# Longer head section with a zone of width 8, the SBUF reuse (gate tile) that makes room for it, and the relation scratch moved into `lone`

A Trainium2 kernel in raw Bass, reviewed for correctness before it was run.

## The reference

~~~python
import numpy as np
import jax
import jax.numpy as jnp
def _softmax(x, axis=-1):
    return jax.nn.softmax(x, axis=axis)
def _gelu(x):
    return jax.nn.gelu(x, approximate=True)
def _silu(x):
    return jax.nn.silu(x)
def _sigmoid(x):
    return jax.nn.sigmoid(x)
def _layernorm(x, axis=-1, eps=1e-05):
    m = jnp.mean(x, axis=axis, keepdims=True)
    v = jnp.var(x, axis=axis, keepdims=True)
    return (x - m) / jnp.sqrt(v + eps)
def _scatter_add(tgt, idx, src, axis=0):
    return tgt.at[idx].add(src)
def _segment_sum(src, seg, n):
    return jax.ops.segment_sum(src, seg, n)
kernel_name = 'mk_gnn_ffn_d1_gnn_r8_f9ee32'
def setup_inputs(seed: int=0):
    np.random.seed(seed)
    _w = jnp.asarray
    def _rec_inputs():
        import jax
        import jax.numpy as jnp
        _gk = jax.random.key(seed)
        x = -0.0003713 + 1 * jax.random.normal(jax.random.fold_in(_gk, 1), (6250, 256), jnp.float32)
        src = jax.random.randint(jax.random.fold_in(_gk, 2), (200000,), 0, 6250, jnp.int32)
        dst = jnp.minimum((6250 * jax.random.uniform(jax.random.fold_in(_gk, 3), (200000,)) ** 2.0).astype(jnp.int32), 49999)
        _o = jnp.argsort(dst, stable=True)
        src = src[_o]
        dst = dst[_o]
        edge_type_16 = jax.random.randint(jax.random.fold_in(_gk, 12), (200000,), 0, 16, jnp.int32)
        return (x, src, dst, edge_type_16)
    x, src, dst, edge_type_16 = _rec_inputs()
    def _L0_gnn_setup():
        import jax, jax.numpy as jnp
        import numpy as np
        N_NODES = 6250
        N_EDGES = 100000
        HDIM = 256
        NUMRELS = 16
        def _gru_cell(x, h, w_ih, w_hh, b_ih, b_hh):
            gi = x @ w_ih.T + b_ih
            gh = h @ w_hh.T + b_hh
            i_r, i_z, i_n = jnp.split(gi, 3, axis=-1)
            h_r, h_z, h_n = jnp.split(gh, 3, axis=-1)
            r = jax.nn.sigmoid(i_r + h_r)
            z = jax.nn.sigmoid(i_z + h_z)
            n = jnp.tanh(i_n + r * h_n)
            return (1.0 - z) * n + z * h
        key = jax.random.key(seed)
        ks = jax.random.split(key, 9)
        h = jax.random.normal(ks[0], (N_NODES, HDIM), dtype=jnp.float32)
        relvectors = jax.random.normal(ks[1], (NUMRELS, HDIM), dtype=jnp.float32)
        s = 1.0 / np.sqrt(HDIM)
        w_ih = jax.random.uniform(ks[2], (3 * HDIM, HDIM), minval=-s, maxval=s, dtype=jnp.float32)
        w_hh = jax.random.uniform(ks[3], (3 * HDIM, HDIM), minval=-s, maxval=s, dtype=jnp.float32)
        b_ih = jax.random.uniform(ks[4], (3 * HDIM,), minval=-s, maxval=s, dtype=jnp.float32)
        b_hh = jax.random.uniform(ks[5], (3 * HDIM,), minval=-s, maxval=s, dtype=jnp.float32)
        edge_src = jax.random.randint(ks[6], (N_EDGES,), 0, N_NODES, dtype=jnp.int32)
        edge_dst = jax.random.randint(ks[7], (N_EDGES,), 0, N_NODES, dtype=jnp.int32)
        edge_rel = jax.random.randint(ks[8], (N_EDGES,), 0, NUMRELS, dtype=jnp.int32)
        return {'h': h, 'relvectors': relvectors, 'w_ih': w_ih, 'w_hh': w_hh, 'b_ih': b_ih, 'b_hh': b_hh, 'edge_src': edge_src, 'edge_dst': edge_dst, 'edge_rel': edge_rel}
    _L0_gnn_all = _L0_gnn_setup()
    _L0_gnn_in = {k: v for k, v in _L0_gnn_all.items() if k in ('relvectors', 'w_ih', 'w_hh', 'b_ih', 'b_hh')}
    del _L0_gnn_all
    def _L0_ffn_setup():
        import jax, jax.numpy as jnp
        import numpy as np
        B, S, D, E, H, K = (4, 512, 256, 8, 512, 2)
        key = jax.random.key(seed)
        ks = jax.random.split(key, 6)
        x = jax.random.normal(ks[0], (B, S, D), jnp.float32)
        Wg = jax.random.normal(ks[1], (D, E), jnp.float32) * 0.02
        bg = jnp.zeros((E,), jnp.float32)
        W1 = jax.random.normal(ks[2], (E, D, H), jnp.float32) * 0.02
        b1 = jnp.zeros((E, H), jnp.float32)
        W2 = jax.random.normal(ks[3], (E, H, D), jnp.float32) * 0.02
        b2 = jnp.zeros((E, D), jnp.float32)
        return {'x': x, 'Wg': Wg, 'bg': bg, 'W1': W1, 'b1': b1, 'W2': W2, 'b2': b2}
    _L0_ffn_all = _L0_ffn_setup()
    _L0_ffn_in = {k: v for k, v in _L0_ffn_all.items() if k in ('Wg', 'bg', 'W1', 'b1', 'W2', 'b2')}
    del _L0_ffn_all
    return {'x': x, 'src': src, 'dst': dst, 'edge_type_16': edge_type_16, 'L0_gnn_relvectors': _L0_gnn_in['relvectors'], 'L0_gnn_w_ih': _L0_gnn_in['w_ih'], 'L0_gnn_w_hh': _L0_gnn_in['w_hh'], 'L0_gnn_b_ih': _L0_gnn_in['b_ih'], 'L0_gnn_b_hh': _L0_gnn_in['b_hh'], 'L0_ffn_Wg': _L0_ffn_in['Wg'], 'L0_ffn_bg': _L0_ffn_in['bg'], 'L0_ffn_W1': _L0_ffn_in['W1'], 'L0_ffn_b1': _L0_ffn_in['b1'], 'L0_ffn_W2': _L0_ffn_in['W2'], 'L0_ffn_b2': _L0_ffn_in['b2']}
def reference(x, src, dst, edge_type_16, L0_gnn_relvectors, L0_gnn_w_ih, L0_gnn_w_hh, L0_gnn_b_ih, L0_gnn_b_hh, L0_ffn_Wg, L0_ffn_bg, L0_ffn_W1, L0_ffn_b1, L0_ffn_W2, L0_ffn_b2):
    import jax
    import jax.numpy as jnp
    def _L0_gnn_ref(h, relvectors, w_ih, w_hh, b_ih, b_hh, edge_src, edge_dst, edge_rel):
        import jax, jax.numpy as jnp
        import numpy as np
        N_NODES = 6250
        N_EDGES = 100000
        HDIM = 256
        NUMRELS = 16
        def _gru_cell(x, h, w_ih, w_hh, b_ih, b_hh):
            gi = x @ w_ih.T + b_ih
            gh = h @ w_hh.T + b_hh
            i_r, i_z, i_n = jnp.split(gi, 3, axis=-1)
            h_r, h_z, h_n = jnp.split(gh, 3, axis=-1)
            r = jax.nn.sigmoid(i_r + h_r)
            z = jax.nn.sigmoid(i_z + h_z)
            n = jnp.tanh(i_n + r * h_n)
            return (1.0 - z) * n + z * h
        msg = h[edge_src] + relvectors[edge_rel]
        red = jax.ops.segment_sum(msg, edge_dst, num_segments=h.shape[0])
        return _gru_cell(red, h, w_ih, w_hh, b_ih, b_hh)
    def _L0_ffn_ref(x, Wg, bg, W1, b1, W2, b2):
        import jax, jax.numpy as jnp
        import numpy as np
        B, S, D, E, H, K = (4, 512, 256, 8, 512, 2)
        Bv, Sv, Dv = x.shape
        gate_scores = x @ Wg + bg
        _, idx = jax.lax.top_k(gate_scores, K)
        mask = jax.nn.one_hot(idx, E, dtype=x.dtype).sum(axis=-2)
        xf = x.reshape(-1, Dv)
        mf = mask.reshape(-1, E)
        h = jax.nn.gelu(jnp.einsum('td,edh->teh', xf, W1) + b1[None], approximate=False)
        y = jnp.einsum('teh,ehd->ted', h, W2) + b2[None]
        out = jnp.einsum('ted,te->td', y, mf)
        return out.reshape(Bv, Sv, Dv)
    x = x + _L0_gnn_ref(_layernorm(x, axis=-1), L0_gnn_relvectors, L0_gnn_w_ih, L0_gnn_w_hh, L0_gnn_b_ih, L0_gnn_b_hh, src, dst, edge_type_16)
    x = x + _L0_ffn_ref(_layernorm(x, axis=-1)[None], L0_ffn_Wg, L0_ffn_bg, L0_ffn_W1, L0_ffn_b1, L0_ffn_W2, L0_ffn_b2)[0]
    return x
_drawn_inputs = setup_inputs
def setup_inputs(seed=0):
    import zlib
    import numpy as np
    out = dict(_drawn_inputs(seed))
    spreads = {'L0_ffn_bg': (0.0, 0.1), 'L0_ffn_b1': (0.0, 0.374), 'L0_ffn_b2': (0.0, 0.1)}
    factors = {'L0_gnn_b_ih': 6.475, 'L0_gnn_b_hh': 7.141}
    for name, (base, spread) in spreads.items():
        noise = np.random.default_rng([zlib.crc32(name.encode()), seed]).standard_normal(out[name].shape)
        drawn = base * np.exp(spread * noise) if base else spread * noise
        out[name] = jnp.asarray(drawn.astype(out[name].dtype))
    for name, factor in factors.items():
        out[name] = (out[name] * factor).astype(out[name].dtype)
    return out
~~~

## The kernel before

This version passed the check below.

Parts that the change does not touch are left out, as marked.

~~~python
from contextlib import ExitStack
from math import ceil, floor, sqrt
import numpy as np
import concourse.bass as bass
from concourse import mybir
F32 = mybir.dt.float32
BF16 = mybir.dt.bfloat16
F16 = mybir.dt.float16
F32R = mybir.dt.float32r
I32 = mybir.dt.int32
I16 = mybir.dt.int16
U8 = mybir.dt.uint8
U32 = mybir.dt.uint32
ALU = mybir.AluOpType
ACT = mybir.ActivationFunctionType
AX = mybir.AxisListType.X
ds = bass.ds
N, D, E, R = 6250, 256, 200000, 16
NE, H = 8, 512
KT = D // 128
HS = H // 128
EPS = 1e-5
UP = 2048.0
DOWN = 1.0 / UP
BIG = 1.0e6
CH = 128
GC = 4
GE = GC * CH
GROUPS = 392
RT = -(-GROUPS // 128)
WIN = 48
STEP_G = 2
SC = STEP_G * GC
PARTS = 3
PD = 2 * D
HEAD = 210
NS = (GROUPS - HEAD) // STEP_G
RING_S = 2
RING_G = RING_S * STEP_G
IDXR = 8
LEAD = 4
STEPS = GROUPS // STEP_G
HI = 49
HIS = HI + 1
ZONES = [(0, 32, 4, 4, 32), (32, 60, 2, 4, 28), (60, 100, 2, 6, 20), (100, 150, 1, 5, 25), (150, 192, 1, 6, 21),
         (192, HEAD, 1, 7, 18)]
WIDTHS = sorted({z[3] for z in ZONES})
AWX = WIDTHS[-1]
FULL = SC * R + 128 - R
GMAX = max(z[4] for z in ZONES)
IOTA = HI * AWX
MERGE = 256
ROWS_IN = 3
BUFS = 10
SUB = 125
T = 2 * SUB
TILES = N // T
LN_ROWS = 48
LN_J = 8
LN_CH = LN_ROWS // LN_J
LN_REST = N - 128 * LN_ROWS
XB = 4
HALVES = 2 * NS
FREE_FROM = HALVES - 28
SPACE = 6
PIECES = 3
SLACK = 2000
BOUNDARY = int(N * (GE * HEAD / E) ** 2) // T
LIVE = 3 * T
LAPS = (N - 1) // LIVE
BANDS = 5
BT = TILES // BANDS
TB = 256
RS = 6528
BLOCKS = (2 * N + NE * (TB - 1)) // TB
XR = 6
PADS = TB
WCH = 1024
WJOBS = 16
def edge_groups():
    out = []
    for first, end, k, aw, _ in reversed(ZONES):
        out += [(row, c, k, aw) for row in range(end - 1, first - 1, -1) for c in range(GC - k, -1, -k)]
    return out
def edge_batches():
    out, at = [], 0
    for first, end, k, aw, size in reversed(ZONES):
        n = (end - first) * GC // k
        assert n % size == 0 and size * aw <= 128 and first % 2 == 0
        out += [(at + m * size, size, aw) for m in range(n // size)]
        at += n
    return out
GROUPED = edge_groups()
BATCHED = edge_batches()
BATCHES = len(BATCHED)
BATCH_OF = [b for b, (_, size, _) in enumerate(BATCHED) for _ in range(size)]
LAST_OF = [first + size - 1 for first, size, _ in BATCHED]
def node_at(edge):
    return N * (min(max(edge, 0), E) / E) ** 2
def merge_start(b):
    return int(node_at(GE * GROUPED[LAST_OF[b]][0] - SLACK))
HEADC = max(T * (BOUNDARY + 1), max(merge_start(b) for b in range(BATCHES)) + MERGE)
RING0 = HEADC
ACOLS = HEADC + LIVE + WIN
assert HEAD % 2 == 0
def edges_to(t):
    p = sqrt(T * t / N)
    return E * p, 6 * sqrt(E * p * (1 - p)) + 100
def plan():
    cost = np.cumsum([k * 0.5 + 0.09 * aw for _, _, k, aw in GROUPED])
    half = [int((c - 1e-9) / cost[-1] * FREE_FROM) for c in cost]
    piece_at, added_at = {}, []
    for b in range(BATCHES):
        first = half[LAST_OF[b]] + 1
        end = half[BATCHED[b + 2][0]] if b + 2 < BATCHES else first + 4
        assert end > first
        for n in range(end - first):
            piece_at[first + n] = (b, n, end - first)
        added_at.append(end + 4)
    ready = []
    for t in range(TILES):
        at = 0
        if t >= BOUNDARY:
            row = GROUPS if t == TILES - 1 else min(GROUPS, ceil(sum(edges_to(t + 1)) / GE))
            at = max(at, row - HEAD + 1)
        if t <= BOUNDARY:
            row = max(0, floor((edges_to(t)[0] - edges_to(t)[1]) / GE))
            last = max(n for n, g in enumerate(GROUPED) if g[0] >= row)
            at = max(at, added_at[BATCH_OF[last]] + 1)
        ready.append(at)
    order, begin, h, left = [], [], WJOBS, list(range(TILES))
    while left:
        can = [t for t in left if ready[t] <= h + 2]
        if can and (not begin or h >= begin[-1] + SPACE):
            tail = [t for t in can if t >= BOUNDARY]
            t = min(tail) if tail else max(can)
            order.append(t)
            begin.append(h)
            left.remove(t)
        h += 1
    return half, piece_at, added_at, order, begin
HALF_OF, PIECE_AT, ADDED_AT, ORDER, BEGIN = plan()
READ = [h + 2 for h in BEGIN]
ENDS = max(BEGIN[-1] + 14, HALVES + 4)
def band_runs():
    bands = []
    for b in range(BANDS):
        runs = []
        for t in sorted(ORDER[b * BT:b * BT + BT]):
            if runs and t == runs[-1][0] + runs[-1][1]:
                runs[-1][1] += 1
            else:
                runs.append([t, 1])
        bands.append([[t, n, -(-n * T // WIN)] for t, n in runs])
    most = max(sum(w for _, _, w in runs) for runs in bands)
    for runs in bands:
        runs[-1][2] += most - sum(w for _, _, w in runs)
    return bands, most
RUNS, BW = band_runs()
assert BW * WIN <= ACOLS
def band_column(i):
    at = 0
    for t, n, w in RUNS[i // BT]:
        if t <= ORDER[i] < t + n:
            return at + T * (ORDER[i] - t)
        at += w * WIN
FREE_TILE = min(i for i in range(TILES) if BEGIN[i] > ADDED_AT[-1])
def groups_of(h):
    return [g for g in range(len(GROUPED)) if HALF_OF[g] == h]
def bursts_of(h):
    out = []
    for g in groups_of(h):
        if out and len(out[-1]) == 1 and GROUPED[g][2] < GC and GROUPED[out[-1][0]][2] < GC:
            out[-1].append(g)
        else:
            out.append([g])
    return out
def stage_of(h, offset):
    return [i for i in range(TILES) if BEGIN[i] + offset == h]
def limits():
    lo, hi = np.zeros(RT * 128), np.full(RT * 128, 4.0 * N)
    for row in range(HEAD, GROUPS):
        read = [t for t, h in zip(ORDER, READ) if h < row - HEAD + 2 and t >= BOUNDARY]
        lo[row] = T * (max(read) + 1) if read else T * BOUNDARY
        hi[row] = T * min([t for t in range(BOUNDARY, TILES) if t not in read], default=TILES) + LIVE - WIN
# ... lines 186 to 192 left out
NCOL = 7 * RT + LAPS + 2 + BATCHES
NROWC = 128
def shape_constants():
    ident = np.eye(128, dtype=np.float32)
    ramp = np.tile(np.concatenate([np.arange(WIN), np.arange(R), np.zeros(128 * len(WIDTHS))]).astype(np.float32), (128, 1))
    for n, aw in enumerate(WIDTHS):
        ramp[:, WIN + R + 128 * n:WIN + R + 128 * (n + 1)] = np.arange(128)[None, :] // aw == np.arange(128)[:, None]
    iota = np.tile(np.concatenate([np.arange(IOTA), [0], np.repeat(np.arange(128), 2)]).astype(np.float16), (128, 1))
    row = np.arange(RT * 128)
    lo, hi = limits()
    tail = row >= HEAD
    chunks, less = np.full(RT * 128, 4), np.full(RT * 128, WIN - 1)
    for first, end, k, aw, _ in ZONES:
# ... lines 206 to 209 left out
    cols += [np.tile(np.float32(LIVE) * np.arange(1, LAPS + 1, dtype=np.float32), (128, 1))]
# ... lines 211 to 216 left out
    pad = np.zeros((128, 2, D + 1), np.int32)
    pad[:, :, D] = N + np.arange(128)[:, None] + 128 * np.arange(2)[None, :]
    assert cols.shape[1] == NCOL
    cols = np.concatenate([cols, np.tile(rows, (128, 1)), pad.reshape(128, -1).view(np.float32)], axis=1)
    return ident, ramp, np.ascontiguousarray(cols), np.concatenate([iota, tri], axis=1)
def gnn_ffn_kernel(nc, x, src, dst, etype, rel, w_ih, w_hh, b_ih, b_hh, Wg, bg, W1, b1, W2, b2,
                   c_ident, c_ramp, c_cols, c_half, out):
    h_dram = nc.dram_tensor("h_table", [N, PD], F16).ap()
    w_dram = nc.dram_tensor("w_parts", [NE, 128, 4 * WCH], F16).ap()
    base_dram = nc.dram_tensor("base_table", [RT * 128 * GC], I32).ap()
    xs_dram = nc.dram_tensor("expert_rows", [NE * RS + TB, D + 1], F32).ap()
    out_dram = nc.dram_tensor("out_rows", [N + PADS, D], F32).ap()
    with ExitStack() as ctx:
        def sb(name, shape, dt=F32):
            return ctx.enter_context(nc.sbuf_tensor(name, shape, dt))
        def sem(name):
            return ctx.enter_context(nc.semaphore(name))
        ident = sb("ident", [128, 128])
        ident16 = sb("ident16", [128, 128], F16)
        ramp = sb("ramp", [128, WIN + R])
        iota = sb("iota", [128, IOTA + 1 + 256], F16)
        twice = iota[:, IOTA + 1:IOTA + 257].rearrange("p (i t) -> p i t", t=2)
        cols = sb("cols", [128, NCOL])
        lo_lim, hi_lim, w_less, is_two, is_four, lap_row, off_row = [cols[:, n * RT:(n + 1) * RT] for n in range(7)]
        laps = cols[:, 7 * RT:7 * RT + LAPS]
        tok = cols[:, 7 * RT + LAPS:7 * RT + LAPS + 2]
        slot_less = cols[:, 7 * RT + LAPS + 2:NCOL]
        tri = sb("tri", [128, 256], F16)
        rowc = sb("rowc", [128, NROWC])
        rels = sb("rels", [128, PARTS, D], BF16)
        wg = sb("wg", [128, KT, NE])
        wg3 = sb("wg3", [128, KT, PARTS, NE], BF16)
        wg_rest = sb("wg_rest", [128, KT, NE])
        bgb = sb("bgb", [128, 2 * NE])
        bias = sb("bias", [128, 44])
        half_rz = sb("half_rz", [128, 4])
        b1c = bias[:, 0:32].rearrange("p (e s) -> p e s", e=NE)
        bihc = bias[:, 32:38]
        bhhc = bias[:, 38:44]
        wmax = sb("wmax", [128, WJOBS])
        wtops = sb("wtops", [128, 3])
        wtop = sb("wtop", [3, 1])
        ones3 = sb("ones3", [3, 128])
        wdiag = sb("wdiag", [3, 3])
        wpow = sb("wpow", [128, 3])
        gbound = sb("gbound", [128, 4])
        scales = sb("scales", [128, 5])
        s1_up, z_down, g_up, s2_up, y_down = [scales[:, n:n + 1] for n in range(5)]
        zero = sb("zero", [128, 1])
        src_t = sb("src_t", [128, GROUPS * GC], I16)
        dst_t = sb("dst_t", [128, GROUPS * GC], I16)
        typ_t = sb("typ_t", [128, GROUPS * GC], U8)
        base_i = sb("base_i", [1, GROUPS - HEAD], I32)
        group_i = sb("group_i", [GMAX, BATCHES], I32)
        group_f = sb("group_f", [GMAX, BATCHES])
        slot_at = sb("slot_at", [128, BATCHES])
        place = sb("place", [128, RT, GC], I32)
        vsum = sb("vsum", [128, 1])
        ok = sb("ok", [128, 1])
        flag = sb("flag", [1, 1], I32)
        carry = sb("carry", [128, NE])
        st = sb("st", [128, LN_J, 6])
        mv = sb("mv", [128, 2, LN_J, 2])
        var = sb("var", [128, 2, LN_J])
        std = sb("std", [128, 2, LN_J])
        rstd = sb("rstd", [128, 2, LN_J])
        nmr = sb("nmr", [128, 2, LN_J])
        idx = sb("idx", [128, IDXR, SC], I32)
        onehot = sb("onehot", [128, 2, SC, WIN], F16)
        onetype = sb("onetype", [128, 2, FULL], F16)
        cts = sb("cts", [128, STEP_G * WIN], F16)
        ramp_w = sb("ramp_w", [128, WIN])
        with ExitStack() as third:
            def late(name, shape, dt=F32):
                return third.enter_context(nc.sbuf_tensor(name, shape, dt))
            w_all = late("w_all", [128, NE, 4 * WCH], F16)
            late("w_gap", [128, (HI * PD + 2 * HIS * 128 - NE * 4 * WCH) // 2])
            late("w_gap2", [128, 4 * WCH])
            xrows = late("xrows", [128, XR, 2, D + 1])
            gT = late("gT", [128, 2, HS, TB])
            gh = late("gh", [128, 2, HS, TB], F16)
            gl = late("gl", [128, 2, HS, TB], F16)
            xh = late("xh", [128, 2, KT, TB], F16)
            xl = late("xl", [128, 2, KT, TB], F16)
            yo = late("yo", [128, 2, 2, D])
            b2bc = late("b2bc", [128, NE, D])
            b1cur = late("b1cur", [128, 2, HS])
            le = late("le", [1, BLOCKS, NE])
            len_ = late("len", [1, BLOCKS, NE])
            brow = late("brow", [1, 8, BLOCKS])
            firsts = late("firsts", [1, 2 * BLOCKS], I32)
            brow_i = late("brow_i", [1, 2 * BLOCKS], I32)
            tab = late("tab", [1, 2 * BLOCKS], I32)
            nb = late("nb", [1, 8 * NE])
            nb_i = late("nb_i", [1, 2 * NE], I32)
        with ExitStack() as first:
            def early(name, shape, dt=F32):
                return first.enter_context(nc.sbuf_tensor(name, shape, dt))
            early("h_place", [128, HI * PD], F16)
            nat = early("nat", [128, 3, RT, GE])
            tmin = early("tmin", [128, GE])
            wnat = early("wnat", [128, 2, 6, D])
            ones = early("ones", [128, 128])
            bias_rows = early("bias_rows", [44, 128])
            early("xc_gap", [128, (HI * PD + 2 * HIS * 128 + RING_G * GC * PD) // 2 - HI * PD // 2 - 3 * RT * GE - GE - 12 * D - 256])
            xc = early("xc", [128, XB, LN_J, D])
            lap_is = early("lap_is", [128, RT * GC, LAPS])
            lap = early("lap", [128, RT, GC])
            viol = early("viol", [128, 3, RT * GC])
            cmax = early("cmax", [128, RT, GC])
            cmin = early("cmin", [128, RT, GC])
            max2 = early("max2", [128, RT, 2])
            max4 = early("max4", [128, RT])
            base4 = early("base4", [128, RT, GC])
        hs = sb("hs", [128, HI, PD], F16)
        amat = sb("amat", [128, 2, HIS, 128], F16)
        ring = sb("ring", [128, RING_G, GC, PD], F16)
        h_in = sb("h_in", [SUB, 2, PD], F16)
        h_h = sb("h_h", [128, KT, T], F32R)
        h_l = sb("h_l", [128, KT, T], F32R)
        red_h = sb("red_h", [128, KT, T], F32R)
        red_l = sb("red_l", [128, KT, T], F32R)
        rT = sb("rT", [128, KT, T])
        zT = sb("zT", [128, KT, T])
        oT = sb("oT", [128, KT, T])
        x1 = sb("x1", [SUB, 2, D])
        xrow = sb("xrow", [SUB, 2, 2, D + 1])
        x2h = sb("x2h", [128, KT, T], F16)
        x2l = sb("x2l", [128, KT, T], F16)
        raw = sb("raw", [128, WCH])
        parts = sb("parts", [128, 2, WCH], F16)
        scores = sb("scores", [SUB, 2, NE])
        top = sb("top", [SUB, 2, 8])
        topi = sb("topi", [SUB, 2, 8], U32)
        topf = sb("topf", [SUB, 2, 8])
        m12 = sb("m12", [SUB, 2, 2, NE])
        mask = sb("mask", [SUB, 2, NE], F16)
        pos = sb("pos", [SUB, 2, NE])
        prod = sb("prod", [SUB, 2, 2, NE])
        slot_f = sb("slot_f", [SUB, 4])
        slots = sb("slots", [SUB, 2, 4], I32)
        with ExitStack() as keys:
            slo_i = keys.enter_context(nc.sbuf_tensor("slo_i", [128, HEAD * GC], I16))
        lone = sb("lone", [128, ROWS_IN, 2 * 2 * 128], F16)
        cone = sb("cone", [128, BUFS, IOTA], F16)
        wone = sb("wone", [128, 2, SC, AWX], F16)
        tone = sb("tone", [128, 2, FULL], F16)
        slo = sb("slo", [128, HEAD * GC], F16)
        comb = sb("comb", [128, HEAD * GC])
        acc = sb("acc", [128, KT, ACOLS])
        with ExitStack() as early:
            to_slots = early.enter_context(nc.sbuf_tensor("to_slots", [GMAX, len(WIDTHS), 128], F32))
        s_h = sb("s_h", [128, D], F32R)
        s_l = sb("s_l", [128, D], F32R)
        mergem = sb("mergem", [128, MERGE], F32R)
        wih_h = sb("wih_h", [128, KT, 3 * D], F32R)
        wih_l = sb("wih_l", [128, KT, 3 * D], F32R)
        whh_h = sb("whh_h", [128, KT, 3 * D], F32R)
        whh_l = sb("whh_l", [128, KT, 3 * D], F32R)
        pads = c_cols[:, NCOL + NROWC:].rearrange("p (j q) -> p j q", j=2)
        nat_i = nat[:, :, :, :].bitcast(I32)
        rel_raw, rel_rest = comb[0:R, 0:D], slo[0:R, 0:2 * D].bitcast(F32)
        P = [ctx.enter_context(nc.psum_tensor(f"P{b}", [128, 512], F32)) for b in range(8)]
        names = """
            s_const s_ones s_pads s_wnat s_weights s_rel s_ln_var s_ln_std s_ln_coef s_ln_h s_part1 s_rest1 s_natf
            s_viol s_violb s_natd s_base s_based s_tr s_dst_out s_tr_out s_flag s_bias s_zero s_small s_init
            s_head
            idx_ready onehots counts_done cts_ready agg_done acc_added
            a_ready a_used a_windows a_group a_moved a_cons a_high a_low a_merged a_added s_groups s_slots
            g_idx g_type g_onehot g_counts g_cts g_agg g_half g_added g_ramp
            h_loaded x_loaded x_stored h_trans hT_ready h_l_ready red_ready hn_done hn_ready r_done r_ready rhn_ready
            z_done z_ready in_done pre_n n_ready gru_ready gru_trans x1_ready var_ready std_ready x2n_ready x2_trans
            x2h_ready x2l_ready scores_done mask_ready ranks_done slots_ready
            raw_loaded w_maxed w_tops w_trans w_diag w_spread w_scales w_high w_low w_stored w_loaded
            head_free tab_ready late_loaded
            tx_done xh_ready xl_ready w1_ready l1_done gelu_done g_high g_low l2_done y_out firsts_ready
            out_written dve_chain late_chain
        """.split()
        (s_const, s_ones, s_pads, s_wnat, s_weights, s_rel, s_ln_var, s_ln_std, s_ln_coef, s_ln_h, s_part1, s_rest1, s_natf,
         s_viol, s_violb, s_natd, s_base, s_based, s_tr, s_dst_out, s_tr_out, s_flag, s_bias, s_zero, s_small, s_init,
         s_head,
         idx_ready, onehots, counts_done, cts_ready, agg_done, acc_added,
         a_ready, a_used, a_windows, a_group, a_moved, a_cons, a_high, a_low, a_merged, a_added, s_groups, s_slots,
         g_idx, g_type, g_onehot, g_counts, g_cts, g_agg, g_half, g_added, g_ramp,
         h_loaded, x_loaded, x_stored, h_trans, hT_ready, h_l_ready, red_ready, hn_done, hn_ready, r_done, r_ready, rhn_ready,
         z_done, z_ready, in_done, pre_n, n_ready, gru_ready, gru_trans, x1_ready, var_ready, std_ready, x2n_ready, x2_trans,
         x2h_ready, x2l_ready, scores_done, mask_ready, ranks_done, slots_ready,
         raw_loaded, w_maxed, w_tops, w_trans, w_diag, w_spread, w_scales, w_high, w_low, w_stored, w_loaded,
         head_free, tab_ready, late_loaded,
         tx_done, xh_ready, xl_ready, w1_ready, l1_done, gelu_done, g_high, g_low, l2_done, y_out, firsts_ready,
         out_written, dve_chain, late_chain) = [sem(n) for n in names]
        s_nat = [sem(f"s_nat{n}") for n in range(3)]
        s_xc = [sem(f"s_xc{c}") for c in range(XB)]
        s_hst = [sem(f"s_hst{c}") for c in range(LN_CH + 1)]
        gathered = [sem(f"gathered{r}") for r in range(RING_G)]
        scattered = [sem(f"scattered{n}") for n in range(2)]
        x_in = [sem(f"x_in{n}") for n in range(XR)]
        y_added = [sem(f"y_added{n}") for n in range(2)]
        def table_whole(eng):
            for c in range(LN_CH + 1):
                eng.wait_ge(s_hst[c], 16)
        def types_of(buf, k):
            return buf[:, k, 0:SC * R].rearrange("p (s r) -> p s r", r=R)
        def types_full(buf, k, j):
            return buf[:, k, j * R:j * R + 128]
        def chunk_pairs(buf, row, size):
            return buf[:, (HEAD - 1 - row) % ROWS_IN, 0:4 * size].rearrange("p (m i t) -> p m i t", m=2, t=2)
        def chunk_rows(c):
            return (128, LN_J) if c < LN_CH else (LN_REST, 1)
        def paths(eng, fast, general):
            eng.wait_ge(s_flag, 1)
            bad = eng.value_load(flag[0:1, 0:1], min_val=0, max_val=4 * RT * GC * 128)
            with eng.If(bad < 1):
                fast()
            with eng.Else():
                general()
            eng.end_ifs()
        def zone_batches():
            at = 0
            for first, end, k, aw, size in ZONES:
                n = (end - first) * GC // (k * size)
                yield first, end, k, aw, size, slice(at, at + n)
                at += n
        def in_tail(t):
            return RING0 + (T * t) % LIVE
        def pass1_at(h):
            return h - 3 if 3 <= h <= WJOBS + 2 else None
        block = ctx.enter_context(nc.Block())
        @block.sync
        def _(sp):
            def load_chunk(c):
                if c < LN_CH:
                    rows = x[c * LN_J * 128:(c + 1) * LN_J * 128, :].rearrange("(j p) d -> p j d", p=128)
                    sp.dma_start(xc[:, c % XB, :, :], rows).then_inc(s_xc[c % XB], 16)
                else:
                    sp.dma_start(xc[0:LN_REST, c % XB, 0, :], x[128 * LN_ROWS:N, :]).then_inc(s_xc[c % XB], 16)
            load_chunk(0)
            load_chunk(1)
            sp.dma_start(to_slots[:, :, :], c_ramp[0:GMAX, WIN + R:].rearrange("p (w s) -> p w s", s=128)).then_inc(s_const, 16)
            for to, a in ((ident, c_ident), (ramp, c_ramp[:, 0:WIN + R]), (iota, c_half[:, 0:IOTA + 257]), (cols, c_cols[:, 0:NCOL])):
                sp.dma_start(to[:, :], a).then_inc(s_const, 16)
            rows = RT - 1
            whole = E // GE - rows * 128
            left = E - (rows * 128 + whole) * GE
            for n, a in enumerate((dst, src, etype)):
                sp.dma_start(nat_i[:, n, 0:rows, :],
                             a[0:rows * 128 * GE].rearrange("(r p e) -> p r e", p=128, e=GE)).then_inc(s_nat[n], 16)
                if n == 0:
                    sp.wait_ge(s_pads, 1)
                at = rows * 128 * GE
                sp.dma_start(nat_i[0:whole, n, rows, :],
                             a[at:at + whole * GE].rearrange("(p e) -> p e", e=GE)).then_inc(s_nat[n], 16)
                at += whole * GE
                sp.dma_start(nat_i[whole:whole + 1, n, rows, 0:left],
                             a[at:at + left].rearrange("(p e) -> p e", p=1)).then_inc(s_nat[n], 16)
                if n < 2:
                    load_chunk(n + 2)
            for n, w in enumerate((w_ih, w_hh)):
                sp.dma_start(wnat[:, n, :, :], w.rearrange("(m p) d -> p m d", p=128)).then_inc(s_wnat, 16)
            sp.dma_start(bias_rows[0:32, :], b1.rearrange("e (s p) -> (e s) p", p=128)).then_inc(s_wnat, 16)
            sp.dma_start(bias_rows[32:38, :], b_ih.rearrange("(m p) -> m p", p=128)).then_inc(s_wnat, 16)
            sp.dma_start(bias_rows[38:44, :], b_hh.rearrange("(m p) -> m p", p=128)).then_inc(s_wnat, 16)
            sp.dma_start(rel_raw, rel).then_inc(s_rel, 16)
            sp.dma_start(wg[:, :, :], Wg.rearrange("(k p) e -> p k e", p=128)).then_inc(s_weights, 16)
            for j in range(2):
                sp.dma_start(bgb[:, j * NE:(j + 1) * NE], bg.rearrange("(a e) -> a e", a=1).to_broadcast([128, NE])).then_inc(s_weights, 16)
            for to, a in ((tri, c_half[:, IOTA + 257:IOTA + 513]), (rowc, c_cols[:, NCOL:NCOL + NROWC])):
                sp.dma_start(to[:, :], a).then_inc(s_weights, 16)
            for c in range(LN_CH + 1):
                sp.wait_ge(s_rest1, c + 1)
                if c + XB <= LN_CH:
                    load_chunk(c + XB)
                if c < LN_CH:
                    rows_ = h_dram[c * LN_J * 128:(c + 1) * LN_J * 128, :].rearrange("(j p) q -> p j q", p=128)
                    sp.dma_start(rows_, hs[:, c * LN_J:(c + 1) * LN_J, :]).then_inc(s_hst[c], 16)
                else:
                    sp.dma_start(h_dram[128 * LN_ROWS:N, :], hs[0:LN_REST, HI - 1, :]).then_inc(s_hst[c], 16)
            sp.wait_ge(s_base, 1)
            sp.dma_start(base_dram.rearrange("(r p c) -> p r c", r=RT, p=128), place[:, :, :]).then_inc(s_based, 16)
            sp.wait_ge(s_based, 16)
            for first, end, k, aw, size, c in zone_batches():
                zone = base_dram[GC * first:GC * end].rearrange("(c g k) -> g c k", g=size, k=k)
                sp.dma_start(group_i[0:size, c].unsqueeze(2), zone[:, :, 0:1], allow_slow_non_contiguous=True).then_inc(s_groups, 16)
            tail = base_dram.rearrange("(n k) -> n k", k=GC)[HEAD:GROUPS, 0:1]
            sp.dma_start(base_i[0:1, :], tail.rearrange("n k -> k n"), allow_slow_non_contiguous=True).then_inc(s_groups, 16)
            table_whole(sp)
# ... lines 503 to 569 left out
        def _(pool):
# ... lines 571 to 604 left out
            def general():
                for b in range(BANDS):
                    with pool.Fori(0, STEPS // RING_S) as q:
                        pool.wait_ge(g_idx, q + (b * (STEPS // RING_S) + 1))
                        pool.nop(nofuse=True)
# ... lines 610 to 631 left out
        def _(act):
# ... lines 633 to 702 left out
            def gate_z(i):
                act.wait_ge(z_done, i + 1)
                for m in range(KT):
                    ins = nc.scalar.activation(zT[:, m, :], P[6][:, m * T:(m + 1) * T], ACT.Tanh, bias=half_rz[:, 2 + m:3 + m], scale=0.5)
                ins.then_inc(z_ready, 1)
            def gate_n(i):
# ... lines 709 to 754 left out
            def general():
                act.wait_ge(s_small, 1)
                for b in range(BANDS):
                    with act.Fori(0, STEPS * BW) as v:
                        act.wait_ge(g_counts, v + (b * (STEPS * BW) + 1))
                        nc.scalar.activation(cts[:, :], P[0][:, 256:256 + STEP_G * WIN], ACT.Copy).then_inc(g_cts, 1)
# ... lines 761 to 798 left out
        def _(dve):
# ... lines 800 to 886 left out
            def small_weights():
                dve.wait_ge(s_rel, 16)
                link(nc.vector.tensor_scalar(rel_rest, rel_raw, UP, None, ALU.mult))
                for part in range(PARTS):
                    link(nc.vector.tensor_copy(rels[0:R, part, :], rel_rest))
                    if part + 1 < PARTS:
                        link(nc.vector.tensor_tensor(rel_rest, rel_rest, rels[0:R, part, :], ALU.subtract))
                dve.wait_ge(s_weights, 16 * 5)
                link(nc.vector.tensor_copy(wg3[:, :, 0, :], wg[:, :, :]))
# ... lines 896 to 940 left out
            def lay_indices(n):
                col = (HEAD + STEP_G * n) * GC
                nc.vector.tensor_copy(idx[:, n % IDXR, :], src_t[:, col:col + SC]).then_inc(idx_ready, 1)
            def build(n):
                col = (HEAD + STEP_G * n) * GC
                nc.vector.tensor_tensor(onehot[:, n % 2, :, :],
                                        dst_t[:, col:col + SC].unsqueeze(2).to_broadcast([128, SC, WIN]),
# ... lines 948 to 965 left out
            def head_keys():
                n = HEAD * GC
                link(nc.vector.tensor_scalar(slo_i[:, :], src_t[:, 0:n], 127, None, ALU.bitwise_and))
                nc.vector.tensor_copy(slo[:, :], slo_i[:, :])
                link(nc.vector.tensor_tensor(comb[:, :], src_t[:, 0:n], slo_i[:, :], ALU.subtract))
                for first, end, k, aw, size, c in zone_batches():
                    ins = nc.vector.tensor_copy(group_f[0:size, c], group_i[0:size, c])
                ins.then_inc(s_groups, 1)
                for first, end, k, aw, size, c in zone_batches():
                    r = slice(GC * first, GC * end)
                    ins = nc.vector.scalar_tensor_tensor(comb[:, r], comb[:, r], aw / 128.0, dst_t[:, r], ALU.mult, ALU.add)
                link(ins)
            def head_slots():
                dve.wait_ge(s_slots, 1)
                link(nc.vector.tensor_tensor(slot_at[:, :], P[4][:, 0:BATCHES], slot_less, ALU.add))
            def head_windows(pair, aw):
                col = SC * (HEAD // 2 - 1 - pair)
                if pair >= 2:
                    last = max(g for g in range(len(GROUPED)) if HEAD // 2 - 1 - GROUPED[g][0] // 2 <= pair - 2)
                    dve.wait_ge(a_group, last + 1)
                nc.vector.tensor_tensor(wone[:, pair % 2, :, 0:aw],
# ... lines 987 to 991 left out
            def head_build(g):
                row, c, k, aw = GROUPED[g]
                order = HEAD - 1 - row
                if c + k == GC:
                    if row % 2 == 1:
                        head_windows(HEAD // 2 - 1 - row // 2, aw)
                    if order >= ROWS_IN:
                        dve.wait_ge(a_used, GC * (order - ROWS_IN + 1))
                    shape = [128, 2, 128, 2]
                    of = slo[:, row * GC:(row + 1) * GC].rearrange("p (m t) -> p m t", t=2)
                    nc.vector.tensor_tensor(chunk_pairs(lone, row, 128), of.unsqueeze(2).to_broadcast(shape),
                                            twice.unsqueeze(1).to_broadcast(shape), ALU.is_equal)
                seq = GC * order + GC - c - k
                for n in range(k):
                    if seq + n >= BUFS:
                        dve.wait_ge(a_used, seq + n - BUFS + 1)
                    col = row * GC + c + n
                    nc.vector.tensor_scalar(cone[:, (seq + n) % BUFS, 0:HI * aw], iota[:, 0:HI * aw], comb[:, col:col + 1], None,
                                            ALU.is_equal).then_inc(a_ready, 1)
            def low_sums(b):
# ... lines 1012 to 1067 left out
            def blend(i):
# ... lines 1069 to 1071 left out
                dve.wait_ge(z_ready, i + 1)
                link(nc.vector.scalar_tensor_tensor(oT[:, :, :], zT[:, :, :], 1.0, oT[:, :, :], ALU.add, ALU.mult))
                nc.vector.scalar_tensor_tensor(oT[:, :, :], oT[:, :, :], 0.5, rT[:, :, :], ALU.mult, ALU.add).then_inc(gru_ready, 1)
            def residual(i):
# ... lines 1076 to 1219 left out
            def general():
# ... lines 1221 to 1244 left out
                for b in range(BANDS):
                    runs = RUNS[b]
                    per_step = BW + len(runs)
                    with dve.Fori(0, STEPS // RING_S) as q:
                        dve.nop(nofuse=True)
                        nc.vector.tensor_copy(idx[:, 0:RING_S, :].rearrange("p r c -> p (r c)"),
                                              src_t[:, ds(q * (RING_S * SC), RING_S * SC)]).then_inc(g_idx, 1)
                        with dve.Fori(0, RING_S) as r:
                            s = q * RING_S + r
                            nc.vector.tensor_tensor(types_of(onetype, 0),
# ... lines 1255 to 1257 left out
                            for n, (first, _, windows) in enumerate(runs):
                                with dve.Fori(0, windows) as w:
                                    window((b * STEPS + s) * BW + (w + done), s, s * per_step + w + (moved + done + n),
                                           w * WIN + done * WIN)
# ... lines 1262 to 1379 left out
        def _(pe):
# ... lines 1381 to 1446 left out
            def chunk_of(g):
                row, c, k, aw = GROUPED[g]
                pair = HEAD // 2 - 1 - row // 2
                at = GC * (row % 2) + c
                return pair, at, k, aw, row, c
            def head_burst(groups):
# ... lines 1453 to 1455 left out
                if pair + 1 > seen[0]:
                    seen[0] = pair + 1
                    pe.wait_ge(a_windows, pair + 1)
                pe.wait_ge(a_ready, GC * (HEAD - 1 - row) + GC - c)
                for g in groups:
                    pair, at, k, aw, row, c = chunk_of(g)
                    src_of, seq = chunk_pairs(lone, row, 128), GC * (HEAD - 1 - row) + GC - c - k
                    for n in range(k):
                        m, t = divmod(c + n, 2)
# ... lines 1465 to 1616 left out
            def general():
# ... lines 1618 to 1621 left out
                for b in range(BANDS):
                    with pe.Fori(0, STEPS // RING_S) as q:
                        n = b * (STEPS // RING_S) + q
                        for r in range(RING_S):
# ... lines 1626 to 1629 left out
                            pe.nop(nofuse=True)
                            with pe.Fori(0, BW) as w:
                                v = s * BW + w
                                pe.wait_ge(g_onehot, v + 1)
# ... lines 1634 to 1701 left out
_INS = ["x", "src", "dst", "edge_type_16", "L0_gnn_relvectors", "L0_gnn_w_ih", "L0_gnn_w_hh", "L0_gnn_b_ih",
        "L0_gnn_b_hh", "L0_ffn_Wg", "L0_ffn_bg", "L0_ffn_W1", "L0_ffn_b1", "L0_ffn_W2", "L0_ffn_b2"]
def kernel(**inputs):
    import numpy as _np
    import concourse.bacc as _bacc
    from concourse import mybir as _mybir
    from concourse.bass_utils import run_bass_kernel_spmd as _run
    nc = _bacc.Bacc("TRN2", target_bir_lowering=False, num_devices=1)
    arrays, args = {}, []
    named = [(n, _np.ascontiguousarray(inputs[n])) for n in _INS]
    named += list(zip(("c_ident", "c_ramp", "c_cols", "c_where"), shape_constants()))
    for name, a in named:
        arrays[f"in_{name}_dram"] = a
        args.append(nc.dram_tensor(f"in_{name}_dram", a.shape, _mybir.dt.from_np(a.dtype), kind="ExternalInput").ap())
    out = nc.dram_tensor("out_0_dram", (N, D), _mybir.dt.float32, kind="ExternalOutput").ap()
# ... lines 1717 to 1720 left out
~~~

## The change

The change moves 20 more edge rows from the gathered tail to the faster one-hot head: `HEAD` goes from 210 to 230, with a new zone of width 8 and batches of 16 groups. `FREE_FROM` is retuned to the shorter tail. To pay for the larger `acc`, `cone`, `slo` and `comb`, `zT` gives its 2000 bytes per partition to `red_h`. The relation scratch `rel_raw` and `rel_rest` moves into `lone`, which is unused until the head build starts.

~~~diff
--- before.py
+++ after.py
@@ -32,9 +32,9 @@
 STEP_G = 2
 SC = STEP_G * GC
 PARTS = 3
 PD = 2 * D
-HEAD = 210
+HEAD = 230
 NS = (GROUPS - HEAD) // STEP_G
 RING_S = 2
 RING_G = RING_S * STEP_G
 IDXR = 8
@@ -42,9 +42,9 @@
 STEPS = GROUPS // STEP_G
 HI = 49
 HIS = HI + 1
 ZONES = [(0, 32, 4, 4, 32), (32, 60, 2, 4, 28), (60, 100, 2, 6, 20), (100, 150, 1, 5, 25), (150, 192, 1, 6, 21),
-         (192, HEAD, 1, 7, 18)]
+         (192, 210, 1, 7, 18), (210, HEAD, 1, 8, 16)]
 WIDTHS = sorted({z[3] for z in ZONES})
 AWX = WIDTHS[-1]
 FULL = SC * R + 128 - R
 GMAX = max(z[4] for z in ZONES)
@@ -60,9 +60,9 @@
 LN_CH = LN_ROWS // LN_J
 LN_REST = N - 128 * LN_ROWS
 XB = 4
 HALVES = 2 * NS
-FREE_FROM = HALVES - 28
+FREE_FROM = HALVES - 20
 SPACE = 6
 PIECES = 3
 SLACK = 2000
 BOUNDARY = int(N * (GE * HEAD / E) ** 2) // T
@@ -333,12 +333,13 @@
         ring = sb("ring", [128, RING_G, GC, PD], F16)
         h_in = sb("h_in", [SUB, 2, PD], F16)
         h_h = sb("h_h", [128, KT, T], F32R)
         h_l = sb("h_l", [128, KT, T], F32R)
+        with ExitStack() as gates:
+            zT = gates.enter_context(nc.sbuf_tensor("zT", [128, KT, T], F32))
         red_h = sb("red_h", [128, KT, T], F32R)
         red_l = sb("red_l", [128, KT, T], F32R)
         rT = sb("rT", [128, KT, T])
-        zT = sb("zT", [128, KT, T])
         oT = sb("oT", [128, KT, T])
         x1 = sb("x1", [SUB, 2, D])
         xrow = sb("xrow", [SUB, 2, 2, D + 1])
         x2h = sb("x2h", [128, KT, T], F16)
@@ -374,9 +375,9 @@
         whh_h = sb("whh_h", [128, KT, 3 * D], F32R)
         whh_l = sb("whh_l", [128, KT, 3 * D], F32R)
         pads = c_cols[:, NCOL + NROWC:].rearrange("p (j q) -> p j q", j=2)
         nat_i = nat[:, :, :, :].bitcast(I32)
-        rel_raw, rel_rest = comb[0:R, 0:D], slo[0:R, 0:2 * D].bitcast(F32)
+        rel_raw, rel_rest = lone[0:R, 0, 0:2 * D].bitcast(F32), lone[0:R, 1, 0:2 * D].bitcast(F32)
         P = [ctx.enter_context(nc.psum_tensor(f"P{b}", [128, 512], F32)) for b in range(8)]
         names = """
             s_const s_ones s_pads s_wnat s_weights s_rel s_ln_var s_ln_std s_ln_coef s_ln_h s_part1 s_rest1 s_natf
             s_viol s_violb s_natd s_base s_based s_tr s_dst_out s_tr_out s_flag s_bias s_zero s_small s_init
~~~

## The check

The check is the build for the chip, then a run in the instruction-level simulator with its race detector on. The run must end, and the outputs must be finite and agree with the reference within bounds. The ways it can end:

A. it passes
B. a data race: two accesses to the same memory (SBUF, PSUM or DRAM) that nothing orders, a PSUM bank conflict among them
C. a semaphore race: a wait that different increments can meet, or an increment or clear that is not ordered with a wait and can change what the wait sees
D. deadlock or hang: instructions wait on each other for ever, whether the build finds the cycle, the simulator stops, or the run times out
E. NaN or inf turns up in an output or on the way
F. wrong values: finite, but they differ from the reference by more than the check allows
G. a read of memory that was never written or still holds another tile's data, or an access out of bounds
H. the build refuses the kernel: no space, an operand or instruction that the hardware rules do not allow, or a check of the builder such as low-precision accumulation
I. the chip stops the program with an error

## The review, before the run

**SBUF layout around `xc` and `lone` (least trusted).** Scoped tensors are released and their space is reused. `xc_gap` is sized so that `xc` starts exactly where `ring` ends, which is where `h_in` starts. `xc` is 4·8·256·4 = 32768 bytes per partition. `lap_is` through `base4` follow, up to about 33776.

Main tensors from the same point, in bytes before the change:
- `h_in` takes 2048, and seven 2000-byte tiles take 14000.
- `x1` takes 2048, `xrow` 4112, `x2h` and `x2l` 2000, `raw` and `parts` 8192.
- The router tiles take 656.

So `lone` began at 33056, just past `xc`. With `zT` placed over `red_h`, everything behind it moves down 2000 bytes and `lone` begins at 31056. Padding each tensor to 32 bytes gives 31232, with the same conclusion. `xc[:, 3]` spans 24576 to 32768.

The new `rel_raw = lone[0:R, 0, 0:2 * D]` therefore lies wholly inside `xc[0:16, 3, 6..7]`. `rel_rest` covers the end of `xc[:, 3]` and then reaches `lap_is`. The old homes, `comb` and `slo`, sit beyond 44000 and never met the early region.

**What orders the writers.** `load_chunk(3)` is issued in the index loop (`load_chunk(n + 2)`, n = 1). `sp.dma_start(rel_raw, rel).then_inc(s_rel, 16)` follows with no wait on `s_xc[3]` or `s_rest1`. The only earlier SP wait is `s_pads`.

The Trainium skill's DMA page says two DMAs on one queue are not ordered without a completion wait, so the two writes race. The layer norm's reads of chunk 3 are not ordered with the relation load either. Chunk 3 is the only chunk in buffer 3 (chunks 0 to 6, `XB = 4`), so no later reload repairs it. If the race were not reported, nodes 3840–3855 and 3968–3983 or the relation vectors would be wrong.

**`zT` over `red_h`.** `gate_z` writes `zT` after `z_done`. This is safe only if every matmul reading `red_h`, the `in` gate included, ends before `z_done`. The semaphore list names `z_done z_ready in_done` in that order, and the PE code is not shown. The next tile's `red_h` must also follow `blend`'s read of `zT`. This is a second possible race.

**Relation scratch against `slo_i`.** `slo_i` now overlaps both scratch rows. The old scratch lay in `comb` and `slo`, which `head_keys` also writes, so `small_weights` must already precede `head_keys` on DVE. Safe.

**`to_slots` against `mergem`.** Five widths make it 2560 bytes, so it now also covers the first 512 bytes of `mergem`. A merge matrix needs `slot_at`, which follows `s_slots`, so this is probably safe.

**Space.** With 32-byte padding the total is about 212608 bytes, against about 208 KiB. It fits narrowly. Without the `zT` overlay it would not.

**Zones.** The new zone has 20·4 = 80 groups, 80 % 16 = 0, 16·8 = 128, and its first row is even. `BATCHES` goes from 27 to 32. `NCOL`, `c_ramp` and `P[4][:, 0:BATCHES]` follow. The new zone's DMA adds 16 to `s_groups`; its main wait is not shown.

**Plan.** `HALVES` = 162 and `FREE_FROM` = 142. A width-8 batch costs about 3.4 halves, so `end > first` holds. The last batch is added at 150, and the last tail tile begins after that, so `FREE_TILE` exists.

**Indices and numerics.** `IOTA` = 392 is exact in fp16. The largest key is 48·8 + 7 = 391. A chunk of 128 edges spans about 5 nodes there, so width 8 suffices. `twice` now starts at an odd fp16 element, which is still element-aligned. `BOUNDARY` becomes 8 and `HEADC` 2276, and `acc` grows with them.

Chances: A 11%, B 75%, C 2%, D 2%, E 1%, F 5%, G 2%, H 2%, I 0%.

Forecast: B

## The result

The version failed with a data race.

~~~text
RaceCondition: Single-core race (core 0)
WRITE(lone) without proper synchronization with prior op WRITE(xc) that updates s_xc3 to 16, but this WRITE only waited on s_xc3 >= 0. Both are SDMA packets (numbered per (queue, engine) ring, over the whole run, in the order their producers registered them): prior is packets on HWDGE queue of SP (qSPDynamicHW) engines 0,1,2,3,4,5,6,7,8,9,10,11,12,13,14,15 (#14 on engine 0); current is packets on HWDGE queue of SP (qSPDynamicHW) engines 0,1,2,3,4,5,6,7,8,9,10,11,12,13,14,15 (#23 on engine 0): the two DMAs spray these bytes over their engines differently (or the simulator does not know which en [cut]
Prior Instruction I-67 :  SP DMACopy out=[dt.float32@xc_set+6144:[[8192, 128], [256, 8], [1, 256]]] in=[dt.float32@in_x_dram_set+786432:[[256, 128], [32768, 8], [1, 256]]] queue=qSPDynamicHW mode=Copy oob_is_err=True cce_op=AluOpType.bypass single_packet=False ant_dge_precooked=True  update:S[s_xc3]+=16
Current Instruction I-76 :  SP DMACopy out=[dt.float32@lone_set:[[768, 16], [1, 256]]] in=[dt.float32@in_L0_gnn_relvectors_dram_set:[[256, 16], [1, 256]]] queue=qSPDynamicHW mode=Copy oob_is_err=True cce_op=AluOpType.bypass single_packet=False ant_dge_precooked=True  update:S[s_rel]+=16
~~~

## The repair

A later version passed the same check. Against the failing version:

~~~diff
--- before.py
+++ after.py
@@ -370,19 +370,19 @@
         s_h = sb("s_h", [128, D], F32R)
         s_l = sb("s_l", [128, D], F32R)
         mergem = sb("mergem", [128, MERGE], F32R)
         wih_h = sb("wih_h", [128, KT, 3 * D], F32R)
         wih_l = sb("wih_l", [128, KT, 3 * D], F32R)
         whh_h = sb("whh_h", [128, KT, 3 * D], F32R)
         whh_l = sb("whh_l", [128, KT, 3 * D], F32R)
         pads = c_cols[:, NCOL + NROWC:].rearrange("p (j q) -> p j q", j=2)
         nat_i = nat[:, :, :, :].bitcast(I32)
-        rel_raw, rel_rest = lone[0:R, 0, 0:2 * D].bitcast(F32), lone[0:R, 1, 0:2 * D].bitcast(F32)
+        rel_raw, rel_rest = comb[0:R, 0:D], slo[0:R, 0:2 * D].bitcast(F32)
         P = [ctx.enter_context(nc.psum_tensor(f"P{b}", [128, 512], F32)) for b in range(8)]
         names = """
             s_const s_ones s_pads s_wnat s_weights s_rel s_ln_var s_ln_std s_ln_coef s_ln_h s_part1 s_rest1 s_natf
             s_viol s_violb s_natd s_base s_based s_tr s_dst_out s_tr_out s_flag s_bias s_zero s_small s_init
             s_head
             idx_ready onehots counts_done cts_ready agg_done acc_added
             a_ready a_used a_windows a_group a_moved a_cons a_high a_low a_merged a_added s_groups s_slots
             g_idx g_type g_onehot g_counts g_cts g_agg g_half g_added g_ramp
             h_loaded x_loaded x_stored h_trans hT_ready h_l_ready red_ready hn_done hn_ready r_done r_ready rhn_ready
~~~

## Why

Two edits combine. `zT` moves into a scoped block so that `red_h` takes the same bytes, and the tensors from `oT` to `lone` begin 2000 bytes lower, counted from the end of `ring`. The scratch for the relation vectors moves to `lone[0:R, 0, 0:2 * D]` and `lone[0:R, 1, 0:2 * D]`.

`xc_gap` is sized so that `xc` begins where `ring` ends, which is where `h_in` begins. Counting bytes per partition from there, `xc` fills 0 to 32768, and its buffer 3 is 24576 to 32768.

Up to `lone` the main tensors are `h_in` (2048), the 2000-byte tiles, `x1` (2048), `xrow` (4112), `x2h` and `x2l` (2000), `raw` and `parts` (8192), and the small router tiles (656). With seven 2000-byte tiles `lone` begins at 33056, past `xc`. With six it begins at 31056 (31232 if each tensor is padded to 32 bytes). The 1024 bytes of `rel_raw` therefore lie inside `xc` buffer 3.

Only SP issues the two loads. `load_chunk(n + 2)` at `n = 1` is `load_chunk(3)`, which fills buffer 3. After it SP issues three loads for `etype`, two for `wnat`, three for `bias_rows`, and then `sp.dma_start(rel_raw, rel).then_inc(s_rel, 16)`. SP waits on no `s_xc[3]` in between; its only earlier wait is `s_pads`.

The message fits this count. The relation load is the ninth DMA after `load_chunk(3)`, which agrees with I-67 to I-76 and packets #14 to #23. The offset `xc_set+6144` is 3·8·256 floats, buffer 3. The step `[768, 16]` is the 3072-byte row of `lone`. "only waited on s_xc3 >= 0" is the missing wait.

By this arithmetic each edit alone avoids this overlap. Scratch in `lone` at 33056 would clear `xc`, though it would lie over `lap_is` (not run). Scratch left in `comb` and `slo` with the shorter layout is the repaired version, which passed.

The repair restores `comb[0:R, 0:D], slo[0:R, 0:2 * D].bitcast(F32)`. In the new layout `slo` begins at about 43184 and `comb` after it. The early tensors end near 33776, so the load no longer touches bytes of `xc`. This cures the fault: the shared bytes are gone, rather than a report being silenced. A wait before the relation load, covering both chunk 3's arrival and the layer norm's reads of it, might also serve if the load is moved behind the loop that waits on `s_rest1`, which issues `load_chunk(4)` (not run): `rel_rest` would still reach `lap_is`, and the order of `small_weights` and the layer norm on DVE is not shown.

The repair touches nothing else. `HEAD = 230`, the width-8 zone, `FREE_FROM = HALVES - 20` and the `zT` overlay all remain in a version that passed, so none of them alone causes this failure; the `zT` overlay does so only together with the moved scratch.

One point is open: whether the relation load, or the later writes to `rel_rest`, would also have raced with the layer norm's reads of chunk 3. The report stops at the first pair of writes.

## On a chip

It could do harm on a chip: the Trainium skill's DMA page says that two DMAs on one queue may finish their writes out of order unless a completion semaphore is waited on. Even in issue order, relation data landing before the layer norm reads chunk 3 would replace part of nodes 3840–3855 and 3968–3983; in the other order the relation vectors would be wrong. Which of these occurs, if either, depends on timing, and no chip run is shown.

## The review in hindsight

The review named the exact pair. The deciding step was adding up the tensors behind `ring` and finding that after the overlay `lone` "begins at 31056", below the 32768 where `xc` ends. It then walked the SP stream and saw that the relation load is issued "with no wait on `s_xc[3]` or `s_rest1`".

Two details need a note. It placed `comb` and `slo` "beyond 44000", which is right for the old layout; in the new one `slo` begins at about 43184. The conclusion that they clear the early tensors holds either way. It also listed `zT` over `red_h` as "a second possible race"; the repaired version keeps that overlay and passes, so the suspicion was not borne out.

## What to carry to other kernels

When a tensor is removed, shrunk or overlaid in a hand-packed layout, recompute the start of every tensor behind it and compare it with each scoped region that reuses the same bytes. When scratch moves to a tensor that is "not used yet", find what else lives at its address at that moment, not just who uses it by name. Two DMAs issued from the same engine into shared bytes are not ordered by issue order; a wait on the first one's completion semaphore before the second is issued orders them.
